# A change to a kernel

A Trainium2 kernel in raw Bass. Each change is traced through the code before it is run; then its result is given, and at the end why.

## The inputs

From the reference program:

~~~python
kernel_name = 'mk_hybrid_d1_jaxref_r8_b0eea7'
~~~

The reference program's inputs, by name, type and shape:

~~~text
L0_attn_a_x: float32 [4, 1024, 128]
L0_attn_a_Wv: float32 [128, 256]
L0_attn_a_bv: float32 [256]
L0_attn_a_Wg: float32 [128, 256]
L0_attn_a_bg: float32 [256]
L0_attn_a_Win: float32 [128, 128]
L0_attn_a_bin_: float32 [128]
L0_attn_a_Wout: float32 [256, 128]
L0_attn_a_bout: float32 [128]
L0_attn_a_g_qq: float32 [128]
L0_attn_a_b_qq: float32 [128]
L0_attn_a_g_qk: float32 [128]
L0_attn_a_b_qk: float32 [128]
L0_attn_a_g_lq: float32 [128]
L0_attn_a_b_lq: float32 [128]
L0_attn_a_g_lk: float32 [128]
L0_attn_a_b_lk: float32 [128]
L0_attn_b_q_w: float32 [16, 64, 128]
L0_attn_b_q_b: float32 [16, 1, 64]
L0_attn_b_k_w: float32 [16, 64, 128]
L0_attn_b_k_b: float32 [16, 1, 64]
L0_attn_b_v_w: float32 [16, 64, 128]
L0_attn_b_v_b: float32 [16, 1, 64]
L0_attn_b_l_w: float32 [128, 1024]
L0_attn_b_l_b: float32 [1, 128]
L0_ffn_Wr: float32 [128, 8]
L0_ffn_W1: float32 [8, 128, 512]
L0_ffn_b1: float32 [8, 512]
L0_ffn_W2: float32 [8, 512, 128]
L0_ffn_b2: float32 [8, 128]
~~~

## The kernel

This version passes the check below. Parts that the changes do not touch are left out, as marked.

~~~python
from contextlib import ExitStack
import concourse.bass as bass
from concourse import mybir
F32 = mybir.dt.float32
F32R = mybir.dt.float32r
BF16 = mybir.dt.bfloat16
U32 = mybir.dt.uint32
I32 = mybir.dt.int32
ALU = mybir.AluOpType
ACT = mybir.ActivationFunctionType
X_AXIS = mybir.AxisListType.X
P = 128
B = 4
S = 1024
T = S // P
HALF = 512
GROUP = 32
INNER = 256
EH = INNER // P
E = 8
CAP = int(S / E * 1.25)
HID = 512
HC = HID // P
SLOTS = E * CAP
ST = SLOTS // P
HEADS = 16
HD = 64
PAIRS = HEADS // 2
EPS = 1e-5
SKIPPED = float(4 * B * SLOTS)
WQ, WK, WV, BQ, BK, BV, WCOLS = 0, P, 2 * P, 3 * P, 3 * P + 1, 3 * P + 2, 4 * P + 2
def bass_hybrid(nc, x, wv, bv, wg, win, wout, bout, cols_a, wr, w1, b1, w2, b2, wqkv, bqk, bvv, wl, bl, out):
    with ExitStack() as keep:
        def sb(name, shape, dt=F32, stack=keep):
            return stack.enter_context(nc.sbuf_tensor(name, shape, dt))
        def sem(name):
            return keep.enter_context(nc.semaphore(name))
        bank = keep.enter_context(nc.psum_tensor("bank", [P, 8, HALF], F32))
        xres = sb("xres", [P, B * T, P])
        xhat = sb("xhat", [P, T, P])
        xhat_r = sb("xhat_r", [P, T, P])
        xT = sb("xT", [P, S])
        ident = sb("ident", [P, P])
        stats = sb("stats", [P, T, 6])
        meanvar = sb("meanvar", [P, T, 2])
        rstd = sb("rstd", [P, T])
# ... lines 47 to 54 left out
        wr_sb = sb("wr_sb", [P, E])
        before = sb("before", [P, P], BF16)
# ... lines 57 to 59 left out
        bl_sb = sb("bl_sb", [P, P])
        bout_sb = sb("bout_sb", [P, P])
        xslots = nc.dram_tensor("xslots", [B * SLOTS, P], F32, kind="Internal").ap()
        yslots = nc.dram_tensor("yslots", [B * SLOTS, P], F32, kind="Internal").ap()
# ... lines 64 to 72 left out
        ln_xhat = sem("ln_xhat")
        ln_tr = sem("ln_tr")
        ln_xT = sem("ln_xT")
        a_xproj, a_gproj, a_vproj, a_lktr = sem("a_xproj"), sem("a_gproj"), sem("a_vproj"), sem("a_lktr")
        a_sq, a_sl, a_kv, a_o, a_out = sem("a_sq"), sem("a_sl"), sem("a_kv"), sem("a_o"), sem("a_out")
        a_xs, a_gs, a_v, a_lkt, a_usq = sem("a_xs"), sem("a_gs"), sem("a_v"), sem("a_lkt"), sem("a_usq")
        a_feat, a_vbias, a_u, a_at = sem("a_feat"), sem("a_vbias"), sem("a_u"), sem("a_at")
        a_state, a_gated, a_res = sem("a_state"), sem("a_gated"), sem("a_res")
        f_lg, f_pos, f_str, f_h, f_y, f_ytr = (sem(n) for n in ("f_lg", "f_pos", "f_str", "f_h", "f_y", "f_ytr"))
        f_sub, f_exp, f_m, f_idx = sem("f_sub"), sem("f_exp"), sem("f_m"), sem("f_idx")
        f_xs, f_ha, f_hd, f_ya, f_ys = (sem(n) for n in ("f_xs", "f_ha", "f_hd", "f_ya", "f_ys"))
        f_sc, f_ld, f_st, f_ga, f_comb = (sem(n) for n in ("f_sc", "f_ld", "f_st", "f_ga", "f_comb"))
# ... lines 85 to 87 left out
        c_ctx, c_out, c_res = sem("c_ctx"), sem("c_out"), sem("c_res")
# ... lines 89 to 91 left out
        def hold(engine, s, value):
            engine.wait_ge(s, value)
            engine.sem_inc(waits, 1)
# ... lines 95 to 99 left out
            def done(self, ins):
                self.n = self.n + 1
                ins.then_inc(self.sem, 1)
            def then(self, ins):
                self.done(ins)
                self.wait()
# ... lines 106 to 113 left out
            c_qk: 2 * T * PAIRS, c_max: 2 * T * PAIRS, c_exp: 2 * T * PAIRS, c_vs: T * PAIRS, c_av: T * PAIRS,
            c_ctx: 2 * PAIRS, c_out: 2 * PAIRS, c_res: 2 * PAIRS,
        }
        def ln_vector(v, step, n, b, xh, bias=None):
            xb = xres[:, bass.ds(b * T, T), :]
            for t in range(T):
                step.done(nc.vector.bn_stats(stats[:, t, :], xres[:, bass.ds(b * T + t, 1), :].rearrange("p a c -> p (a c)")))
            hold(v, dve_step, step.n)
            for t in range(T):
                ins = nc.vector.bn_aggr(meanvar[:, t, :], stats[:, t, :])
            step.then(ins)
            step.then(nc.vector.tensor_scalar(varp[:], meanvar[:, :, 1], EPS, None, ALU.add))
            step.done(nc.vector.tensor_scalar(half_var[:], varp[:], -0.5, None, ALU.mult))
            step.then(nc.vector.tensor_scalar(newton[:].bitcast(I32), varp[:].bitcast(I32), 1, None, ALU.arith_shift_right))
            step.then(nc.vector.tensor_tensor(rstd[:].bitcast(I32), magic[:], newton[:].bitcast(I32), ALU.subtract))
            for _ in range(4):
                step.then(nc.vector.tensor_tensor(newton[:], rstd[:], rstd[:], ALU.mult))
                step.then(nc.vector.tensor_tensor(newton[:], newton[:], half_var[:], ALU.mult))
                step.then(nc.vector.scalar_tensor_tensor(out=rstd[:], in0=newton[:], scalar=1.5, in1=rstd[:],
                                                         op0=ALU.add, op1=ALU.mult))
            v.wait_ge(ln_tr, n * T)
            for t in range(T):
                nc.vector.tensor_scalar(xh[:, t, :], xres[:, bass.ds(b * T + t, 1), :].rearrange("p a c -> p (a c)"),
                                        meanvar[:, t, 0:1], rstd[:, t:t + 1], ALU.subtract, ALU.mult).then_inc(ln_xhat, 1)
            if bias is not None:
                v.wait_ge(ln_xhat, (n + 1) * T)
                step.done(nc.vector.tensor_tensor(xb, xb, bias[:].unsqueeze(1).to_broadcast([P, T, P]), ALU.add))
        def ln_tensor(pe, n, xh):
            for t in range(T):
                pe.wait_ge(ln_xhat, n * T + t + 1)
                nc.tensor.transpose(bank[:, t // 4, (t % 4) * P:(t % 4 + 1) * P], xh[:, t, :], ident[:]).then_inc(ln_tr, 1)
        def ln_scalar(a, n):
            for h in range(2):
                a.wait_ge(ln_tr, n * T + 4 * (h + 1))
                nc.scalar.activation(xT[:, h * HALF:(h + 1) * HALF], bank[:, h, :], ACT.Copy).then_inc(ln_xT, 1)
        def cols(i, n=P):
            return slice(i * n, (i + 1) * n)
        stage_f = keep
# ... lines 152 to 160 left out
        wtok = sb("wtok", [P, 2, T], stack=stage_f)
        wtok_ring = sb("wtok_ring", [P, B, 2 * T], stack=stage_f)
# ... lines 163 to 169 left out
        hT = sb("hT", [P, 2, HC, CAP], stack=stage_f)
        yT = sb("yT", [P, SLOTS], stack=stage_f)
        yg = sb("yg", [P, 2, T, P], stack=stage_f)
        TR = [(2, 0, 4), (3, 4, 8), (4, 8, ST)]
        def over_e(t):
            return t.unsqueeze(2).to_broadcast([P, T, E])
        def route_tensor(pe, m, n):
            ln_tensor(pe, n, xhat_r)
            pe.wait_ge(ln_xT, 2 * n + 2)
            for t in range(T):
                ins = nc.tensor.matmul(bank[:, 0, t * E:(t + 1) * E], xT[:, cols(t)], wr_sb[:], start=True, stop=True)
            ins.then_inc(f_lg, 1)
        def positions(pe, m):
            pe.wait_ge(f_m, m + 1)
            pos = bank[:, 1, 0:T * E].rearrange("p (t e) -> p t e", e=E)
            nc.tensor.matmul(bank[:, 1, 0:T * E], before[:], chosen[:].rearrange("p t e -> p (t e)"), start=True, stop=False)
            for t in range(T - 1):
                ins = nc.tensor.matmul(pos[:, t + 1:T, :], ones[:], chosen[:, t:t + 1, :].to_broadcast([P, T - 1 - t, E]),
                                       start=False, stop=(t == T - 2))
            ins.then_inc(f_pos, 1)
        def experts_tensor(pe, m, between):
            pe.wait_ge(f_ld, 16 * (m + 1))
            for bk, lo, hi in TR:
                for i in range(lo, hi):
                    nc.tensor.transpose(bank[:, bk, cols(i - lo)], slots_sb[:, i, :], ident[:]).then_inc(f_str, 1)
            pe.wait_ge(f_xs, 3 * (m + 1))
            def up(e):
                if e >= 2:
                    pe.wait_ge(f_ha, E * m + e - 1)
                for c in range(HC):
                    ins = nc.tensor.matmul(bank[:, 2 + 2 * (e % 2) + c // 2, cols(c % 2, CAP)], w1_sb[:, e, cols(c)],
                                           xsT[:, cols(e, CAP)], start=True, stop=True)
                    if c % 2:
                        ins.then_inc(f_h, 1)
            def down(e):
                pe.wait_ge(f_ha, E * m + e + 1)
                if e >= 2:
                    pe.wait_ge(f_ya, E * m + e - 1)
                for c in range(HC):
                    ins = nc.tensor.matmul(bank[:, 6 + e % 2, 0:CAP], w2_sb[:, e, c, :], hT[:, e % 2, c, :],
                                           start=(c == 0), stop=(c == HC - 1))
                ins.then_inc(f_y, 1)
            up(0)
            for e in range(1, E):
                up(e)
                down(e - 1)
                if e == 3:
                    between()
            down(E - 1)
            pe.wait_ge(f_ya, E * (m + 1))
            for bk, lo, hi in TR:
                for i in range(lo, hi):
                    nc.tensor.transpose(bank[:, bk, cols(i - lo)], yT[:, cols(i)], ident[:]).then_inc(f_ytr, 1)
        def behind_tensor(pe, m, n, experts):
            route_tensor(pe, m, n)
            if experts:
                experts_tensor(pe, m - 1, lambda: positions(pe, m))
            else:
                positions(pe, m)
        def route_scalar(a, m, n):
            ln_scalar(a, n)
            a.wait_ge(f_sub, m + 1)
            nc.scalar.activation(ex[:], lg[:], ACT.Exp).then_inc(f_exp, 1)
        def experts_scalar(a, m):
            for bk, lo, hi in TR:
                a.wait_ge(f_str, ST * m + hi)
                nc.scalar.activation(xsT[:, lo * P:hi * P], bank[:, bk, 0:(hi - lo) * P], ACT.Copy).then_inc(f_xs, 1)
            def hidden(e):
                if e >= 2:
                    a.wait_ge(f_y, E * m + e - 1)
                for c in range(HC):
                    if c % 2 == 0:
                        a.wait_ge(f_h, 2 * E * m + 2 * e + c // 2 + 1)
                    ins = nc.scalar.activation(hT[:, e % 2, c, :], bank[:, 2 + 2 * (e % 2) + c // 2, cols(c % 2, CAP)],
                                               ACT.Relu, bias=b1_sb[:, e * HC + c:e * HC + c + 1])
                ins.then_inc(f_ha, 1)
            def answer(e):
                a.wait_ge(f_y, E * m + e + 1)
                nc.scalar.activation(yT[:, cols(e, CAP)], bank[:, 6 + e % 2, 0:CAP], ACT.Identity,
                                     bias=b2_sb[:, e:e + 1]).then_inc(f_ya, 1)
            hidden(0)
            for e in range(1, E):
                hidden(e)
                answer(e - 1)
            answer(E - 1)
            for bk, lo, hi in TR:
                a.wait_ge(f_ytr, ST * m + hi)
                nc.scalar.activation(slots_sb[:, lo:hi, :], bank[:, bk, 0:(hi - lo) * P].rearrange("p (t c) -> p t c", c=P),
                                     ACT.Copy).then_inc(f_ys, 1)
        def route_vector(v, step, m, n, b):
            hold(v, f_ld, 16 * m)
            ln_vector(v, step, n, b, xhat_r)
            v.wait_ge(f_lg, m + 1)
            logits = bank[:, 0, 0:T * E].rearrange("p (t e) -> p t e", e=E)
            step.then(nc.vector.tensor_reduce(nmax[:], logits, X_AXIS, ALU.max))
            nc.vector.tensor_tensor(lg[:], logits, over_e(nmax[:]), ALU.subtract).then_inc(f_sub, 1)
            v.wait_ge(f_exp, m + 1)
            step.then(nc.vector.tensor_reduce(rsum[:], ex[:], X_AXIS, ALU.add))
            step.then(nc.vector.reciprocal(rinv[:], rsum[:]))
            step.then(nc.vector.tensor_tensor(pr[:], ex[:], over_e(rinv[:]), ALU.mult))
            p_now = pr
            for k in range(2):
                step.then(nc.vector.tensor_reduce(ptop[:, k, :], p_now[:], X_AXIS, ALU.max))
                step.then(nc.vector.tensor_tensor(eq[:], p_now[:], over_e(ptop[:, k, :]), ALU.is_equal))
                step.then(nc.vector.tensor_tensor(key[:], eq[:], rev[:].unsqueeze(1).to_broadcast([P, T, E]), ALU.mult))
                step.then(nc.vector.tensor_reduce(rk[:], key[:], X_AXIS, ALU.max))
                step.then(nc.vector.tensor_tensor(oh[k][:], key[:], over_e(rk[:]), ALU.is_equal))
                if k == 0:
                    step.then(nc.vector.scalar_tensor_tensor(out=pr2[:], in0=oh[0][:], scalar=-2.0, in1=pr[:],
                                                             op0=ALU.mult, op1=ALU.add))
                    p_now = pr2
            nc.vector.tensor_tensor(chosen[:], oh[0][:], oh[1][:], ALU.add).then_inc(f_m, 1)
            v.wait_ge(f_pos, m + 1)
            pos = bank[:, 1, 0:T * E].rearrange("p (t e) -> p t e", e=E)
            step.done(nc.vector.tensor_scalar(keepmat[:], pos, float(CAP), None, ALU.is_lt))
            step.then(nc.vector.tensor_scalar(tmp[:], pos, float(CAP - 1), None, ALU.min))
            step.then(nc.vector.tensor_tensor(rowmat[:], tmp[:],
                                              rowbase[:, bass.ds(b, 1), :].to_broadcast([P, T, E]), ALU.add))
            for k in range(2):
                step.then(nc.vector.tensor_tensor(tmp[:], oh[k][:], rowmat[:], ALU.mult))
                step.then(nc.vector.tensor_reduce(rowf[:, k, :], tmp[:], X_AXIS, ALU.add))
                step.then(nc.vector.tensor_tensor(tmp[:], oh[k][:], keepmat[:], ALU.mult))
                step.then(nc.vector.tensor_reduce(kept[:, k, :], tmp[:], X_AXIS, ALU.add))
            step.done(nc.vector.tensor_copy(row_ring[:, bass.ds(b, 1), :].rearrange("p a c -> p (a c)"),
                                            rowf[:].rearrange("p k t -> p (k t)")))
            step.then(nc.vector.tensor_scalar(skip[:], kept[:], -SKIPPED, SKIPPED, ALU.mult, ALU.add))
            step.done(nc.vector.tensor_tensor(wtok_ring[:, bass.ds(b, 1), :].rearrange("p a c -> p (a c)"),
                                              ptop[:].rearrange("p k t -> p (k t)"), kept[:].rearrange("p k t -> p (k t)"), ALU.mult))
            nc.vector.tensor_tensor(row_s[:], rowf[:], skip[:], ALU.add).then_inc(f_idx, 1)
        ROUTE_STEPS = 4 + 5 + 1 + 5 + 3 + 8 + 3
        LN_STEPS = T + 1 + 4 + 12
        def combine_vector(v, step, m, b):
            step.then(nc.vector.tensor_copy(wtok[:].rearrange("p k t -> p (k t)"),
                                            wtok_ring[:, bass.ds(b, 1), :].rearrange("p a c -> p (a c)")))
            v.wait_ge(f_ga, 256 * m)
            for k in range(2):
                for t in range(T):
                    xr = xres[:, bass.ds(b * T + t, 1), :].rearrange("p a c -> p (a c)")
                    ins = nc.vector.scalar_tensor_tensor(out=xr, in0=yg[:, k, t, :], scalar=wtok[:, k, t:t + 1], in1=xr,
                                                         op0=ALU.mult, op1=ALU.add)
                    ins.then_inc(f_comb, 1)
                hold(v, f_comb, 2 * T * m + T * (k + 1))
        def scatter(p, m):
            hold(p, f_idx, m + 1)
            for k in range(2):
                for t in range(T):
                    nc.gpsimd.indirect_dma_start(out=xslots[:, :], out_offset=bass.IndirectOffsetOnAxis(ap=row_s[:, k, t:t + 1], axis=0),
                                                 in_=xhat_r[:, t, :], in_offset=None,
                                                 bounds_check=B * SLOTS - 1, oob_is_err=False).then_inc(f_sc, 16)
        def gather(p, step, m, b):
            hold(p, f_comb, 2 * T * m)
# ... lines 321 to 355 left out
        gatedT = sb("gatedT", [P, EH, S], stack=stage_a)
        KV_BANK = [2, 2, 3, 3, 4, 4, 5]
        def a_tensor(pe, r, n):
            ln_tensor(pe, n, xhat)
            pe.wait_ge(f_ys, 3 * max(r - 1, 1) if isinstance(r, int) else 3 * (r - 1))
            for h in range(2):
                pe.wait_ge(ln_xT, 2 * n + h + 1)
                nc.tensor.matmul(bank[:, 2 + h, :], win_sb[:], xT[:, cols(h, HALF)], start=True, stop=True).then_inc(a_xproj, 1)
            for e in range(EH):
                for h in range(2):
                    nc.tensor.matmul(bank[:, 4 + 2 * e + h, :], wg_sb[:, cols(e)], xT[:, cols(h, HALF)],
                                     start=True, stop=True).then_inc(a_gproj, 1)
            for t in range(T):
                if t == 4:
                    pe.wait_ge(a_xs, 2 * r + 2)
                nc.tensor.matmul(bank[:, t // 2, cols(t % 2, INNER)], xT[:, cols(t)], wv_sb[:],
                                 start=True, stop=True).then_inc(a_vproj, 1)
            pe.wait_ge(a_gs, 4 * r + 2)
            pe.wait_ge(a_feat, 4 * r + 1)
            for t in range(T):
                nc.tensor.transpose(bank[:, 4 + t // 4, cols(t % 4)], lkT[:, cols(t)], ident[:]).then_inc(a_lktr, 1)
            pe.wait_ge(a_gs, 4 * r + 4)
            pe.wait_ge(a_feat, 4 * r + 3)
            for t in range(T):
                nc.tensor.matmul(bank[:, 6 + t // 4, cols(t % 4)], qkT[:, cols(t)], qqT[:, cols(t)],
                                 start=True, stop=True).then_inc(a_sq, 1)
            pe.wait_ge(a_feat, 4 * r + 4)
            pe.wait_ge(a_vbias, 4 * r + 2)
# ... lines 384 to 404 left out
                    ins = nc.tensor.matmul(bank[:, 2 + t // 4, cols(t % 4)], gatedT[:, e, cols(t)], wout_sb[:, e, :],
                                           start=(e == 0), stop=(e == EH - 1))
                ins.then_inc(a_out, 1)
        def a_scalar(a, r, n):
            ln_scalar(a, n)
            for h in range(2):
                a.wait_ge(a_xproj, 2 * r + h + 1)
                nc.scalar.activation(base[:, cols(h, HALF)], bank[:, 2 + h, :], ACT.Silu, bias=ca[:, 2:3]).then_inc(a_xs, 1)
            for e in range(EH):
                for h in range(2):
                    a.wait_ge(a_gproj, 4 * r + 2 * e + h + 1)
                    nc.scalar.activation(gateT[:, e, cols(h, HALF)], bank[:, 4 + 2 * e + h, :], ACT.Silu,
                                         bias=ca[:, e:e + 1]).then_inc(a_gs, 1)
            for k in range(4):
                a.wait_ge(a_vbias, 4 * r + k + 1)
                nc.scalar.activation(vact[:, 2 * k:2 * k + 2, :], vpre[:, 2 * k:2 * k + 2, :], ACT.Silu).then_inc(a_v, 1)
            for h in range(2):
                a.wait_ge(a_lktr, T * r + 4 * (h + 1))
                nc.scalar.activation(lk[:, 4 * h:4 * h + 4, :], bank[:, 4 + h, :].rearrange("p (t c) -> p t c", c=P),
                                     ACT.Copy).then_inc(a_lkt, 1)
            for h in range(2):
                a.wait_ge(a_u, 2 * r + h + 1)
                nc.scalar.activation(relu_sq[:, cols(h, HALF)], relu_m[:, cols(h, HALF)], ACT.Square).then_inc(a_usq, 1)
        def a_vector(v, step, r, n, b):
            ln_vector(v, step, n, b, xhat, bout_sb)
            v.wait_ge(a_xs, 2 * r + 2)
            for dst, c in ((lkT, 9), (qkT, 5), (qqT, 3), (lqT, 7)):
                nc.vector.tensor_scalar(dst[:], base[:], ca[:, c:c + 1], ca[:, c + 1:c + 2], ALU.mult, ALU.add).then_inc(a_feat, 1)
            for k in range(4):
                v.wait_ge(a_vproj, T * r + 2 * (k + 1))
                nc.vector.tensor_tensor(vpre[:, 2 * k:2 * k + 2, :], bank[:, k, :].rearrange("p (t c) -> p t c", c=INNER),
                                        bv_sb[:].unsqueeze(1).to_broadcast([P, 2, INNER]), ALU.add).then_inc(a_vbias, 1)
            for h in range(2):
                v.wait_ge(a_sq, T * r + 4 * (h + 1))
                nc.vector.scalar_tensor_tensor(
                    out=relu_m[:, cols(h, HALF)].rearrange("p (t c) -> p t c", c=P),
                    in0=bank[:, 6 + h, :].rearrange("p (t c) -> p t c", c=P), scalar=0.0,
                    in1=m_quad[:].unsqueeze(1).to_broadcast([P, 4, P]), op0=ALU.max, op1=ALU.mult).then_inc(a_u, 1)
            for h in range(2):
                v.wait_ge(a_sl, T * r + 4 * (h + 1))
                step.done(nc.vector.tensor_tensor(
                    lin_m[:, cols(h, HALF)].rearrange("p (t c) -> p t c", c=P),
                    bank[:, h, :].rearrange("p (t c) -> p t c", c=P),
                    m_lin[:].unsqueeze(1).to_broadcast([P, 4, P]), ALU.mult))
            step.wait()
            for h in range(2):
                v.wait_ge(a_usq, 2 * r + h + 1)
                nc.vector.tensor_tensor(attnT[:, cols(h, HALF)], relu_sq[:, cols(h, HALF)], lin_m[:, cols(h, HALF)],
                                        ALU.add).then_inc(a_at, 1)
            for t in range(1, T):
                v.wait_ge(a_kv, 7 * r + min(t + t % 2, T - 1))
                kv = bank[:, KV_BANK[t - 1], cols((t - 1) % 2, INNER)]
                if t == 1:
                    nc.vector.tensor_copy(state[:, t, :], kv).then_inc(a_state, 1)
                else:
                    v.wait_ge(a_state, 7 * r + t - 1)
                    nc.vector.tensor_tensor(state[:, t, :], kv, state[:, t - 1, :], ALU.add).then_inc(a_state, 1)
            for e in range(EH):
                for h in range(2):
                    v.wait_ge(a_o, 2 * T * r + T * e + 4 * (h + 1))
                    nc.vector.tensor_tensor(gatedT[:, e, cols(h, HALF)], bank[:, (6 if e == 0 else 0) + h, :],
                                            gateT[:, e, cols(h, HALF)], ALU.mult).then_inc(a_gated, 1)
            for h in range(2):
                v.wait_ge(a_out, T * r + 4 * (h + 1))
                xr = xres[:, bass.ds(b * T + 4 * h, 4), :]
                nc.vector.tensor_tensor(xr, bank[:, 2 + h, :].rearrange("p (t c) -> p t c", c=P), xr, ALU.add).then_inc(a_res, 1)
            hold(v, a_res, 2 * r + 2)
# ... lines 472 to 485 left out
        SC = [(0, 1), (2, 3)]
        CX = (4, 5)
        PJ = (6, 7)
        SPAN = 2 * T
# ... lines 490 to 518 left out
        def out_vector(v, pi, b, n):
            v.wait_ge(c_out, 2 * pi + n + 1)
            if n == 0:
                v.wait_ge(c_res, 2 * pi)
            xr = xres[:, bass.ds(b * T + 4 * n, 4), :]
            nc.vector.tensor_tensor(xr, bank[:, PJ[n], :].rearrange("p (t c) -> p t c", c=P), xr, ALU.add).then_inc(c_res, 1)
# ... lines 525 to 558 left out
        def scores(pe, par, j, g, first=False):
# ... lines 560 to 578 left out
        def score_max(v, g, s):
            for h in range(2):
                v.wait_ge(c_qk, 2 * g + h + 1)
                nc.vector.tensor_reduce(nmx[:, 2 * s + h:2 * s + h + 1], bank[:, SC[h][0]:SC[h][0] + 2, :],
                                        mybir.AxisListType.XY, ALU.max, negate=True).then_inc(c_max, 1)
        def score_exp(a, g, s):
            for h in range(2):
                a.wait_ge(c_max, 2 * g + h + 1)
                nc.scalar.activation(prob[s][h][:].rearrange("p (n c) -> p n c", c=HALF), bank[:, SC[h][0]:SC[h][0] + 2, :],
                                     ACT.Exp, bias=nmx[:, 2 * s + h:2 * s + h + 1],
                                     accum_out=zsum[:, 2 * s + h:2 * s + h + 1]).then_inc(c_exp, 1)
# ... lines 590 to 596 left out
        def steps_of(g0, pair0):
            for s in range(SPAN):
                yield s, s // T, s % T, g0 + s, pair0 + s // T
# ... lines 600 to 613 left out
        def ctx_evac(a, pi):
            a.wait_ge(c_av, T * (pi + 1))
            a.wait_ge(c_out, 2 * pi)
            for n in range(2):
                nc.scalar.activation(ctxT[:, cols(n, HALF)], bank[:, CX[n], :], ACT.Copy).then_inc(c_ctx, 1)
        def c_body_scalar(a, g0, pair0, first, last):
            for s, par, j, g, pi in steps_of(g0, pair0):
                if j == 0 and not (first and par == 0):
# ... lines 622 to 625 left out
                    if j == 0 or (last and par == 1):
                        a.wait_ge(c_av, g)
                    score_exp(a, g + 1, (j + 1) % 2)
        def c_body_vector(v, step, g0, pair0, b, first, last):
            for s, par, j, g, pi in steps_of(g0, pair0):
                if not (last and s == SPAN - 1):
                    score_max(v, g + 1, (j + 1) % 2)
                if j == 0 and not first:
                    out_vector(v, pi - 2, b, 1)
                if 1 <= j < 7 and not (last and par == 1):
                    proj_lo(v, 1 - par, pi + 1, j - 1)
                if j == T - 1 and not (first and par == 0):
                    out_vector(v, pi - 1, b, 0)
                if not (last and s == SPAN - 1):
                    v.wait_ge(c_av, g)
                    scale_v(v, step, (par + (j + 1) // T) % 2, (j + 1) % T, g + 1)
        MIDDLE = PAIRS // 2 - 2
        def c_tensor(pe, r, n):
            ln_tensor(pe, n, xhat)
            pe.wait_ge(ln_xT, 2 * n + 2)
            pe.wait_ge(f_ys, 3 * (r + B - 1))
            g0, p0 = PAIRS * T * r, PAIRS * r
            for k in range(6):
                project(pe, 0, p0, k)
            pe.wait_ge(c_dup, 32 * (p0 + 1))
            pe.wait_ge(c_pev, 6 * p0 + 4)
            scores(pe, 0, 0, g0, first=True)
            c_body_tensor(pe, g0, p0, 0, True, False)
            with pe.Fori(1, 1 + MIDDLE) as it:
                c_body_tensor(pe, g0 + SPAN * it, p0 + 2 * it, 2 * it, False, False)
            it = 1 + MIDDLE
            c_body_tensor(pe, g0 + SPAN * it, p0 + 2 * it, 2 * it, False, True)
            for h in range(2):
                out_tensor(pe, p0 + PAIRS - 1, PAIRS - 1, h, True)
        def c_scalar(a, r, n):
            ln_scalar(a, n)
            g0, p0 = PAIRS * T * r, PAIRS * r
            for k in range(4):
                proj_hi(a, 0, p0, k)
            score_exp(a, g0, 0)
            c_body_scalar(a, g0, p0, True, False)
            with a.Fori(1, 1 + MIDDLE) as it:
                c_body_scalar(a, g0 + SPAN * it, p0 + 2 * it, False, False)
            it = 1 + MIDDLE
            c_body_scalar(a, g0 + SPAN * it, p0 + 2 * it, False, True)
            ctx_evac(a, p0 + PAIRS - 1)
        def c_vector(v, step, r, n, b):
            ln_vector(v, step, n, b, xhat, bl_sb)
            g0, p0 = PAIRS * T * r, PAIRS * r
            for k in range(6):
                proj_lo(v, 0, p0, k)
            score_max(v, g0, 0)
            scale_v(v, step, 0, 0, g0)
            begin = step.n
            c_body_vector(v, step, g0, p0, b, True, False)
            with v.Fori(1, 1 + MIDDLE) as it:
                step.n = begin + SPAN * it
                c_body_vector(v, step, g0 + SPAN * it, p0 + 2 * it, b, False, False)
            it = 1 + MIDDLE
            step.n = begin + SPAN * it
            c_body_vector(v, step, g0 + SPAN * it, p0 + 2 * it, b, False, True)
            out_vector(v, p0 + PAIRS - 2, b, 1)
            for h in range(2):
                out_vector(v, p0 + PAIRS - 1, b, h)
            hold(v, c_res, 2 * (p0 + PAIRS))
        def stage_pair(sp, pi, pair_row, par):
            hold(sp, c_pev, 6 * (pi - 1))
            sp.dma_start(ws[par][:], wall[:, bass.ds(pair_row, 1), :].rearrange("p a c -> p (a c)")).then_inc(c_stage[par], 16)
        def c_sync(sp, r, pair_loads):
            p0 = PAIRS * r
# ... lines 696 to 706 left out
        ITER_A = [0, 1]
        @block.sync
        def _(sp):
            xv = x.rearrange("(t p) c -> p t c", p=P)
            sp.dma_start(xres[:, 0:T, :], xv[:, 0:T, :]).then_inc(load_x0, 16)
            for dst, src in ((win_sb, win), (ca, cols_a), (wg_sb, wg), (wv_sb, wv)):
                sp.dma_start(dst[:], src).then_inc(load_a, 16)
            sp.dma_start(bout_sb[:], bout.partition_broadcast(P)).then_inc(load_a, 16)
            sp.dma_start(bv_sb[:], bv.partition_broadcast(P)).then_inc(load_a, 16)
            sp.dma_start(wout_sb[:], wout.rearrange("(e p) c -> p e c", p=P)).then_inc(load_a, 16)
            sp.dma_start(xres[:, T:, :], xv[:, T:, :]).then_inc(load_x, 16)
            sp.dma_start(wr_sb[:], wr).then_inc(load_f, 16)
            sp.dma_start(bl_sb[:], bl.partition_broadcast(P)).then_inc(load_f, 16)
            sp.dma_start(b1_sb[:], b1).then_inc(load_f, 16)
            sp.dma_start(b2_sb[:], b2).then_inc(load_f, 16)
            sp.wait_ge(zeroed, ZEROED)
            sp.dma_start(w1_sb[:], w1.rearrange("e p h -> p e h")).then_inc(load_f, 16)
            sp.dma_start(w2_sb[:], w2.rearrange("e (c p) n -> p e c n", p=P)).then_inc(load_f, 16)
            load_slots(sp, 1, 0)
            store_slots(sp, 1, 0)
            with sp.Fori(2, B) as b:
                load_slots(sp, b, b - 1)
                store_slots(sp, b, b - 1)
            sp.wait_ge(a_res, 2 * (B + 1))
            sp.dma_start(wall[:, :, 0:3 * P], wqkv).then_inc(load_c, 16)
            sp.dma_start(wall[:, :, BQ:BQ + 2], bqk).then_inc(load_c, 16)
            sp.dma_start(wall[:, :, BV:BV + P], bvv.partition_broadcast(P)).then_inc(load_c, 16)
            sp.dma_start(wl_sb[:], wl).then_inc(load_c, 16)
            sp.wait_ge(scaled, 1)
            with sp.Fori(0, B) as b:
                c_sync(sp, b + 1, lambda: load_slots(sp, B + b, (b + B - 1) % B))
                store_slots(sp, B + b, (b + B - 1) % B)
            load_slots(sp, 2 * B, B - 1)
            for b in range(B):
                if b == B - 2:
                    store_slots(sp, 2 * B, B - 1)
                sp.wait_ge(f_comb, 2 * T * (B + b + 2))
                sp.dma_start(out[b * S:(b + 1) * S, :].rearrange("(t p) c -> p t c", p=P),
                             xres[:, b * T:(b + 1) * T, :]).then_inc(stored, 16)
            sp.wait_ge(stored, 16 * B)
# ... lines 747 to 793 left out
        def _(a):
            a.wait_ge(consts, 1)
            a.wait_ge(load_a, 112)
            for k in ITER_A:
                a_scalar(a, k + 1, 2 * k + 1)
                route_scalar(a, k + 1, 2 * k + 2)
                if k == 1:
                    a.wait_ge(load_f, 96)
                    experts_scalar(a, k)
            with a.Fori(2, B) as b:
                a_scalar(a, b + 1, 2 * b + 1)
                route_scalar(a, b + 1, 2 * b + 2)
                experts_scalar(a, b)
            with a.Fori(0, B) as b:
                c_scalar(a, b + 1, 2 * (B + b) + 1)
                route_scalar(a, B + b + 1, 2 * (B + b) + 2)
                experts_scalar(a, B + b)
            experts_scalar(a, 2 * B)
        @block.vector
        def _(v):
            v.wait_ge(consts, 1)
            v.wait_ge(load_x0, 16)
            v.wait_ge(load_a, 112)
            step = Steps(v, dve_step)
            for k in ITER_A:
                a_vector(v, step, k + 1, 2 * k + 1, k)
                if k == 0:
                    v.wait_ge(load_x, 16)
                    v.wait_ge(zeroed, ZEROED)
                route_vector(v, step, k + 1, 2 * k + 2, k)
            begin, per = step.n, 2 * LN_STEPS + 3 + ROUTE_STEPS + 1
            with v.Fori(2, B) as b:
                step.n = begin + (b - 2) * per
                a_vector(v, step, b + 1, 2 * b + 1, b)
                route_vector(v, step, b + 1, 2 * b + 2, b)
                combine_vector(v, step, b - 1, b - 2)
            step.n = begin + (B - 2) * per
            v.wait_ge(load_c, 64)
            step.done(nc.vector.tensor_scalar(wall[:, :, WQ:WQ + P], wall[:, :, WQ:WQ + P], HD ** -0.5, None, ALU.mult))
            nc.vector.tensor_scalar(wall[:, :, BQ:BQ + 1], wall[:, :, BQ:BQ + 1], HD ** -0.5, None, ALU.mult).then_inc(scaled, 1)
            begin, per = step.n, 2 * LN_STEPS + 1 + PAIRS * T + ROUTE_STEPS + 1
            with v.Fori(0, B) as b:
                step.n = begin + b * per
                c_vector(v, step, b + 1, 2 * (B + b) + 1, b)
                route_vector(v, step, B + b + 1, 2 * (B + b) + 2, b)
                combine_vector(v, step, B + b - 1, (b + 2) % B)
            step.n = begin + B * per
            combine_vector(v, step, 2 * B - 1, B - 2)
            combine_vector(v, step, 2 * B, B - 1)
        @block.tensor
        def _(pe):
            pe.wait_ge(consts, 1)
            pe.wait_ge(load_a, 112)
            for k in ITER_A:
                a_tensor(pe, k + 1, 2 * k + 1)
                if k == 0:
                    pe.wait_ge(load_f, 96)
                behind_tensor(pe, k + 1, 2 * k + 2, k > 0)
            with pe.Fori(2, B) as b:
                a_tensor(pe, b + 1, 2 * b + 1)
                behind_tensor(pe, b + 1, 2 * b + 2, True)
            with pe.Fori(0, B) as b:
                c_tensor(pe, b + 1, 2 * (B + b) + 1)
                behind_tensor(pe, B + b + 1, 2 * (B + b) + 2, True)
            experts_tensor(pe, 2 * B, lambda: None)
ZEROED = 2 * 16 * (B * ST // T)
def kernel(**inputs):
    import numpy as np
    import concourse.bacc as bacc
    from concourse.bass_utils import run_bass_kernel_spmd
    def get(name):
        return np.asarray(inputs["L0_" + name])
    def attn(name):
        return get("attn_a_" + name)
# ... lines 868 to 880 left out
    args = {n: nc.dram_tensor("in_" + n, a.shape, mybir.dt.from_np(a.dtype), kind="ExternalInput").ap() for n, a in arrays.items()}
    result = nc.dram_tensor("out_x", (B * S, P), F32, kind="ExternalOutput").ap()
# ... lines 883 to 886 left out
~~~

## The check

Each version is built for the chip and then run in the instruction-level simulator with its race detector on. The run must end, and the outputs must be finite and agree with the reference within bounds. A version can fail by a data race, a semaphore race, a deadlock, NaN or inf, wrong values, a read of memory that it has not written, or a refusal by the build. The simulator fills memory that was never written with NaN and refuses most reads of bytes that still belong to an earlier tile.

## Change 1, to the kernel above

~~~diff
--- before.py
+++ after.py
@@ -40,6 +40,7 @@
         xhat = sb("xhat", [P, T, P])
         xhat_r = sb("xhat_r", [P, T, P])
         xT = sb("xT", [P, S])
+        xT_r = sb("xT_r", [P, S])
         ident = sb("ident", [P, P])
         stats = sb("stats", [P, T, 6])
         meanvar = sb("meanvar", [P, T, 2])
@@ -114,8 +115,7 @@
             c_qk: 2 * T * PAIRS, c_max: 2 * T * PAIRS, c_exp: 2 * T * PAIRS, c_vs: T * PAIRS, c_av: T * PAIRS,
             c_ctx: 2 * PAIRS, c_out: 2 * PAIRS, c_res: 2 * PAIRS,
         }
-        def ln_vector(v, step, n, b, xh, bias=None):
-            xb = xres[:, bass.ds(b * T, T), :]
+        def ln_vector(v, step, n, b, xh):
             for t in range(T):
                 step.done(nc.vector.bn_stats(stats[:, t, :], xres[:, bass.ds(b * T + t, 1), :].rearrange("p a c -> p (a c)")))
             hold(v, dve_step, step.n)
@@ -131,21 +131,23 @@
                 step.then(nc.vector.tensor_tensor(newton[:], newton[:], half_var[:], ALU.mult))
                 step.then(nc.vector.scalar_tensor_tensor(out=rstd[:], in0=newton[:], scalar=1.5, in1=rstd[:],
                                                          op0=ALU.add, op1=ALU.mult))
-            v.wait_ge(ln_tr, n * T)
+            if not (isinstance(n, int) and n == 1):
+                v.wait_ge(ln_tr, (n - 1) * T)
             for t in range(T):
                 nc.vector.tensor_scalar(xh[:, t, :], xres[:, bass.ds(b * T + t, 1), :].rearrange("p a c -> p (a c)"),
                                         meanvar[:, t, 0:1], rstd[:, t:t + 1], ALU.subtract, ALU.mult).then_inc(ln_xhat, 1)
-            if bias is not None:
-                v.wait_ge(ln_xhat, (n + 1) * T)
-                step.done(nc.vector.tensor_tensor(xb, xb, bias[:].unsqueeze(1).to_broadcast([P, T, P]), ALU.add))
-        def ln_tensor(pe, n, xh):
+        def bias_vector(v, step, n, b, bias):
+            xb = xres[:, bass.ds(b * T, T), :]
+            v.wait_ge(ln_xhat, (n + 1) * T)
+            step.done(nc.vector.tensor_tensor(xb, xb, bias[:].unsqueeze(1).to_broadcast([P, T, P]), ALU.add))
+        def ln_tensor(pe, n, xh, bk):
             for t in range(T):
                 pe.wait_ge(ln_xhat, n * T + t + 1)
-                nc.tensor.transpose(bank[:, t // 4, (t % 4) * P:(t % 4 + 1) * P], xh[:, t, :], ident[:]).then_inc(ln_tr, 1)
-        def ln_scalar(a, n):
+                nc.tensor.transpose(bank[:, bk + t // 4, (t % 4) * P:(t % 4 + 1) * P], xh[:, t, :], ident[:]).then_inc(ln_tr, 1)
+        def ln_scalar(a, n, dst, bk):
             for h in range(2):
                 a.wait_ge(ln_tr, n * T + 4 * (h + 1))
-                nc.scalar.activation(xT[:, h * HALF:(h + 1) * HALF], bank[:, h, :], ACT.Copy).then_inc(ln_xT, 1)
+                nc.scalar.activation(dst[:, h * HALF:(h + 1) * HALF], bank[:, bk + h, :], ACT.Copy).then_inc(ln_xT, 1)
         def cols(i, n=P):
             return slice(i * n, (i + 1) * n)
         stage_f = keep
@@ -170,14 +172,14 @@
         hT = sb("hT", [P, 2, HC, CAP], stack=stage_f)
         yT = sb("yT", [P, SLOTS], stack=stage_f)
         yg = sb("yg", [P, 2, T, P], stack=stage_f)
+        LN_ROUTE, LN_MAIN = 0, 5
         TR = [(2, 0, 4), (3, 4, 8), (4, 8, ST)]
         def over_e(t):
             return t.unsqueeze(2).to_broadcast([P, T, E])
-        def route_tensor(pe, m, n):
-            ln_tensor(pe, n, xhat_r)
+        def logits_tensor(pe, m, n):
             pe.wait_ge(ln_xT, 2 * n + 2)
             for t in range(T):
-                ins = nc.tensor.matmul(bank[:, 0, t * E:(t + 1) * E], xT[:, cols(t)], wr_sb[:], start=True, stop=True)
+                ins = nc.tensor.matmul(bank[:, 0, t * E:(t + 1) * E], xT_r[:, cols(t)], wr_sb[:], start=True, stop=True)
             ins.then_inc(f_lg, 1)
         def positions(pe, m):
             pe.wait_ge(f_m, m + 1)
@@ -187,7 +189,7 @@
                 ins = nc.tensor.matmul(pos[:, t + 1:T, :], ones[:], chosen[:, t:t + 1, :].to_broadcast([P, T - 1 - t, E]),
                                        start=False, stop=(t == T - 2))
             ins.then_inc(f_pos, 1)
-        def experts_tensor(pe, m, between):
+        def experts_tensor(pe, m, beside):
             pe.wait_ge(f_ld, 16 * (m + 1))
             for bk, lo, hi in TR:
                 for i in range(lo, hi):
@@ -213,24 +215,52 @@
             for e in range(1, E):
                 up(e)
                 down(e - 1)
-                if e == 3:
-                    between()
+                beside(e)
             down(E - 1)
             pe.wait_ge(f_ya, E * (m + 1))
             for bk, lo, hi in TR:
                 for i in range(lo, hi):
                     nc.tensor.transpose(bank[:, bk, cols(i - lo)], yT[:, cols(i)], ident[:]).then_inc(f_ytr, 1)
-        def behind_tensor(pe, m, n, experts):
-            route_tensor(pe, m, n)
-            if experts:
-                experts_tensor(pe, m - 1, lambda: positions(pe, m))
+        def behind_tensor(pe, m, n, with_experts):
+            def beside(e):
+                if e == 3:
+                    ln_tensor(pe, n, xhat_r, LN_ROUTE)
+                if e == 5:
+                    logits_tensor(pe, m, n)
+            if with_experts:
+                experts_tensor(pe, m - 1, beside)
             else:
-                positions(pe, m)
-        def route_scalar(a, m, n):
-            ln_scalar(a, n)
+                beside(3)
+                beside(5)
+            ln_tensor(pe, n + 1, xhat, LN_MAIN)
+            positions(pe, m)
+        def last_behind_tensor(pe, m, n):
+            def beside(e):
+                if e == 3:
+                    positions(pe, m)
+            ln_tensor(pe, n, xhat_r, LN_ROUTE)
+            logits_tensor(pe, m, n)
+            experts_tensor(pe, m - 1, beside)
+        def probs_scalar(a, m):
             a.wait_ge(f_sub, m + 1)
             nc.scalar.activation(ex[:], lg[:], ACT.Exp).then_inc(f_exp, 1)
-        def experts_scalar(a, m):
+        def behind_scalar(a, m, n, with_experts):
+            def beside(e):
+                if e == 3:
+                    ln_scalar(a, n, xT_r, LN_ROUTE)
+                if e == 6:
+                    probs_scalar(a, m)
+            if with_experts:
+                experts_scalar(a, m - 1, beside)
+            else:
+                beside(3)
+                beside(6)
+            ln_scalar(a, n + 1, xT, LN_MAIN)
+        def last_behind_scalar(a, m, n):
+            ln_scalar(a, n, xT_r, LN_ROUTE)
+            probs_scalar(a, m)
+            experts_scalar(a, m - 1, lambda e: None)
+        def experts_scalar(a, m, beside):
             for bk, lo, hi in TR:
                 a.wait_ge(f_str, ST * m + hi)
                 nc.scalar.activation(xsT[:, lo * P:hi * P], bank[:, bk, 0:(hi - lo) * P], ACT.Copy).then_inc(f_xs, 1)
@@ -251,14 +281,16 @@
             for e in range(1, E):
                 hidden(e)
                 answer(e - 1)
+                beside(e)
             answer(E - 1)
             for bk, lo, hi in TR:
                 a.wait_ge(f_ytr, ST * m + hi)
                 nc.scalar.activation(slots_sb[:, lo:hi, :], bank[:, bk, 0:(hi - lo) * P].rearrange("p (t c) -> p t c", c=P),
                                      ACT.Copy).then_inc(f_ys, 1)
-        def route_vector(v, step, m, n, b):
+        def route_norm_vector(v, step, m, n, b):
             hold(v, f_ld, 16 * m)
             ln_vector(v, step, n, b, xhat_r)
+        def route_vector(v, step, m, b):
             v.wait_ge(f_lg, m + 1)
             logits = bank[:, 0, 0:T * E].rearrange("p (t e) -> p t e", e=E)
             step.then(nc.vector.tensor_reduce(nmax[:], logits, X_AXIS, ALU.max))
@@ -298,17 +330,21 @@
             nc.vector.tensor_tensor(row_s[:], rowf[:], skip[:], ALU.add).then_inc(f_idx, 1)
         ROUTE_STEPS = 4 + 5 + 1 + 5 + 3 + 8 + 3
         LN_STEPS = T + 1 + 4 + 12
+        def combine_tiles(v, step, m, b, k, tiles):
+            if k == 0 and tiles[0] == 0:
+                step.then(nc.vector.tensor_copy(wtok[:].rearrange("p k t -> p (k t)"),
+                                                wtok_ring[:, bass.ds(b, 1), :].rearrange("p a c -> p (a c)")))
+                hold(v, f_ga, 256 * m)
+            if k == 1 and tiles[0] == 0:
+                hold(v, f_comb, 2 * T * m + T)
+            for t in tiles:
+                xr = xres[:, bass.ds(b * T + t, 1), :].rearrange("p a c -> p (a c)")
+                nc.vector.scalar_tensor_tensor(out=xr, in0=yg[:, k, t, :], scalar=wtok[:, k, t:t + 1], in1=xr,
+                                               op0=ALU.mult, op1=ALU.add).then_inc(f_comb, 1)
         def combine_vector(v, step, m, b):
-            step.then(nc.vector.tensor_copy(wtok[:].rearrange("p k t -> p (k t)"),
-                                            wtok_ring[:, bass.ds(b, 1), :].rearrange("p a c -> p (a c)")))
-            v.wait_ge(f_ga, 256 * m)
             for k in range(2):
-                for t in range(T):
-                    xr = xres[:, bass.ds(b * T + t, 1), :].rearrange("p a c -> p (a c)")
-                    ins = nc.vector.scalar_tensor_tensor(out=xr, in0=yg[:, k, t, :], scalar=wtok[:, k, t:t + 1], in1=xr,
-                                                         op0=ALU.mult, op1=ALU.add)
-                    ins.then_inc(f_comb, 1)
-                hold(v, f_comb, 2 * T * m + T * (k + 1))
+                combine_tiles(v, step, m, b, k, range(T))
+            hold(v, f_comb, 2 * T * (m + 1))
         def scatter(p, m):
             hold(p, f_idx, m + 1)
             for k in range(2):
@@ -356,15 +392,17 @@
         gatedT = sb("gatedT", [P, EH, S], stack=stage_a)
         KV_BANK = [2, 2, 3, 3, 4, 4, 5]
         def a_tensor(pe, r, n):
-            ln_tensor(pe, n, xhat)
-            pe.wait_ge(f_ys, 3 * max(r - 1, 1) if isinstance(r, int) else 3 * (r - 1))
+            if not (isinstance(r, int) and r <= 2):
+                pe.wait_ge(f_ys, 3 * (r - 1))
             for h in range(2):
                 pe.wait_ge(ln_xT, 2 * n + h + 1)
                 nc.tensor.matmul(bank[:, 2 + h, :], win_sb[:], xT[:, cols(h, HALF)], start=True, stop=True).then_inc(a_xproj, 1)
+            pe.wait_ge(ln_xT, 2 * n + 2)
             for e in range(EH):
                 for h in range(2):
                     nc.tensor.matmul(bank[:, 4 + 2 * e + h, :], wg_sb[:, cols(e)], xT[:, cols(h, HALF)],
                                      start=True, stop=True).then_inc(a_gproj, 1)
+            pe.wait_ge(f_idx, r)
             for t in range(T):
                 if t == 4:
                     pe.wait_ge(a_xs, 2 * r + 2)
@@ -405,8 +443,7 @@
                     ins = nc.tensor.matmul(bank[:, 2 + t // 4, cols(t % 4)], gatedT[:, e, cols(t)], wout_sb[:, e, :],
                                            start=(e == 0), stop=(e == EH - 1))
                 ins.then_inc(a_out, 1)
-        def a_scalar(a, r, n):
-            ln_scalar(a, n)
+        def a_scalar(a, r):
             for h in range(2):
                 a.wait_ge(a_xproj, 2 * r + h + 1)
                 nc.scalar.activation(base[:, cols(h, HALF)], bank[:, 2 + h, :], ACT.Silu, bias=ca[:, 2:3]).then_inc(a_xs, 1)
@@ -426,7 +463,7 @@
                 a.wait_ge(a_u, 2 * r + h + 1)
                 nc.scalar.activation(relu_sq[:, cols(h, HALF)], relu_m[:, cols(h, HALF)], ACT.Square).then_inc(a_usq, 1)
         def a_vector(v, step, r, n, b):
-            ln_vector(v, step, n, b, xhat, bout_sb)
+            bias_vector(v, step, n, b, bout_sb)
             v.wait_ge(a_xs, 2 * r + 2)
             for dst, c in ((lkT, 9), (qkT, 5), (qqT, 3), (lqT, 7)):
                 nc.vector.tensor_scalar(dst[:], base[:], ca[:, c:c + 1], ca[:, c + 1:c + 2], ALU.mult, ALU.add).then_inc(a_feat, 1)
@@ -626,7 +663,7 @@
                     if j == 0 or (last and par == 1):
                         a.wait_ge(c_av, g)
                     score_exp(a, g + 1, (j + 1) % 2)
-        def c_body_vector(v, step, g0, pair0, b, first, last):
+        def c_body_vector(v, step, g0, pair0, b, first, last, m=None, b_comb=None):
             for s, par, j, g, pi in steps_of(g0, pair0):
                 if not (last and s == SPAN - 1):
                     score_max(v, g + 1, (j + 1) % 2)
@@ -639,9 +676,10 @@
                 if not (last and s == SPAN - 1):
                     v.wait_ge(c_av, g)
                     scale_v(v, step, (par + (j + 1) // T) % 2, (j + 1) % T, g + 1)
+                if last and par == 1:
+                    combine_tiles(v, step, m, b_comb, j // 4, [2 * (j % 4), 2 * (j % 4) + 1])
         MIDDLE = PAIRS // 2 - 2
         def c_tensor(pe, r, n):
-            ln_tensor(pe, n, xhat)
             pe.wait_ge(ln_xT, 2 * n + 2)
             pe.wait_ge(f_ys, 3 * (r + B - 1))
             g0, p0 = PAIRS * T * r, PAIRS * r
@@ -657,8 +695,7 @@
             c_body_tensor(pe, g0 + SPAN * it, p0 + 2 * it, 2 * it, False, True)
             for h in range(2):
                 out_tensor(pe, p0 + PAIRS - 1, PAIRS - 1, h, True)
-        def c_scalar(a, r, n):
-            ln_scalar(a, n)
+        def c_scalar(a, r):
             g0, p0 = PAIRS * T * r, PAIRS * r
             for k in range(4):
                 proj_hi(a, 0, p0, k)
@@ -669,8 +706,8 @@
             it = 1 + MIDDLE
             c_body_scalar(a, g0 + SPAN * it, p0 + 2 * it, False, True)
             ctx_evac(a, p0 + PAIRS - 1)
-        def c_vector(v, step, r, n, b):
-            ln_vector(v, step, n, b, xhat, bl_sb)
+        def c_vector(v, step, r, n, b, b_comb):
+            bias_vector(v, step, n, b, bl_sb)
             g0, p0 = PAIRS * T * r, PAIRS * r
             for k in range(6):
                 proj_lo(v, 0, p0, k)
@@ -683,7 +720,7 @@
                 c_body_vector(v, step, g0 + SPAN * it, p0 + 2 * it, b, False, False)
             it = 1 + MIDDLE
             step.n = begin + SPAN * it
-            c_body_vector(v, step, g0 + SPAN * it, p0 + 2 * it, b, False, True)
+            c_body_vector(v, step, g0 + SPAN * it, p0 + 2 * it, b, False, True, r + B - 2, b_comb)
             out_vector(v, p0 + PAIRS - 2, b, 1)
             for h in range(2):
                 out_vector(v, p0 + PAIRS - 1, b, h)
@@ -794,56 +831,66 @@
         def _(a):
             a.wait_ge(consts, 1)
             a.wait_ge(load_a, 112)
+            ln_scalar(a, 1, xT, LN_MAIN)
             for k in ITER_A:
-                a_scalar(a, k + 1, 2 * k + 1)
-                route_scalar(a, k + 1, 2 * k + 2)
+                a_scalar(a, k + 1)
                 if k == 1:
                     a.wait_ge(load_f, 96)
-                    experts_scalar(a, k)
+                behind_scalar(a, k + 1, 2 * k + 2, k > 0)
             with a.Fori(2, B) as b:
-                a_scalar(a, b + 1, 2 * b + 1)
-                route_scalar(a, b + 1, 2 * b + 2)
-                experts_scalar(a, b)
-            with a.Fori(0, B) as b:
-                c_scalar(a, b + 1, 2 * (B + b) + 1)
-                route_scalar(a, B + b + 1, 2 * (B + b) + 2)
-                experts_scalar(a, B + b)
-            experts_scalar(a, 2 * B)
+                a_scalar(a, b + 1)
+                behind_scalar(a, b + 1, 2 * b + 2, True)
+            with a.Fori(0, B - 1) as b:
+                c_scalar(a, b + 1)
+                behind_scalar(a, B + b + 1, 2 * (B + b) + 2, True)
+            c_scalar(a, B)
+            last_behind_scalar(a, 2 * B, 4 * B)
+            experts_scalar(a, 2 * B, lambda e: None)
         @block.vector
         def _(v):
             v.wait_ge(consts, 1)
             v.wait_ge(load_x0, 16)
             v.wait_ge(load_a, 112)
             step = Steps(v, dve_step)
+            ln_vector(v, step, 1, 0, xhat)
             for k in ITER_A:
                 a_vector(v, step, k + 1, 2 * k + 1, k)
                 if k == 0:
                     v.wait_ge(load_x, 16)
                     v.wait_ge(zeroed, ZEROED)
-                route_vector(v, step, k + 1, 2 * k + 2, k)
+                route_norm_vector(v, step, k + 1, 2 * k + 2, k)
+                ln_vector(v, step, 2 * k + 3, k + 1, xhat)
+                route_vector(v, step, k + 1, k)
             begin, per = step.n, 2 * LN_STEPS + 3 + ROUTE_STEPS + 1
             with v.Fori(2, B) as b:
                 step.n = begin + (b - 2) * per
                 a_vector(v, step, b + 1, 2 * b + 1, b)
-                route_vector(v, step, b + 1, 2 * b + 2, b)
                 combine_vector(v, step, b - 1, b - 2)
+                route_norm_vector(v, step, b + 1, 2 * b + 2, b)
+                ln_vector(v, step, 2 * b + 3, (b + 1) % B, xhat)
+                route_vector(v, step, b + 1, b)
             step.n = begin + (B - 2) * per
             v.wait_ge(load_c, 64)
             step.done(nc.vector.tensor_scalar(wall[:, :, WQ:WQ + P], wall[:, :, WQ:WQ + P], HD ** -0.5, None, ALU.mult))
             nc.vector.tensor_scalar(wall[:, :, BQ:BQ + 1], wall[:, :, BQ:BQ + 1], HD ** -0.5, None, ALU.mult).then_inc(scaled, 1)
             begin, per = step.n, 2 * LN_STEPS + 1 + PAIRS * T + ROUTE_STEPS + 1
-            with v.Fori(0, B) as b:
+            with v.Fori(0, B - 1) as b:
                 step.n = begin + b * per
-                c_vector(v, step, b + 1, 2 * (B + b) + 1, b)
-                route_vector(v, step, B + b + 1, 2 * (B + b) + 2, b)
-                combine_vector(v, step, B + b - 1, (b + 2) % B)
-            step.n = begin + B * per
+                c_vector(v, step, b + 1, 2 * (B + b) + 1, b, (b + 2) % B)
+                route_norm_vector(v, step, B + b + 1, 2 * (B + b) + 2, b)
+                ln_vector(v, step, 2 * (B + b) + 3, b + 1, xhat)
+                route_vector(v, step, B + b + 1, b)
+            step.n = begin + (B - 1) * per
+            c_vector(v, step, B, 4 * B - 1, B - 1, 1)
+            route_norm_vector(v, step, 2 * B, 4 * B, B - 1)
+            route_vector(v, step, 2 * B, B - 1)
             combine_vector(v, step, 2 * B - 1, B - 2)
             combine_vector(v, step, 2 * B, B - 1)
         @block.tensor
         def _(pe):
             pe.wait_ge(consts, 1)
             pe.wait_ge(load_a, 112)
+            ln_tensor(pe, 1, xhat, LN_MAIN)
             for k in ITER_A:
                 a_tensor(pe, k + 1, 2 * k + 1)
                 if k == 0:
@@ -852,10 +899,12 @@
             with pe.Fori(2, B) as b:
                 a_tensor(pe, b + 1, 2 * b + 1)
                 behind_tensor(pe, b + 1, 2 * b + 2, True)
-            with pe.Fori(0, B) as b:
+            with pe.Fori(0, B - 1) as b:
                 c_tensor(pe, b + 1, 2 * (B + b) + 1)
                 behind_tensor(pe, B + b + 1, 2 * (B + b) + 2, True)
-            experts_tensor(pe, 2 * B, lambda: None)
+            c_tensor(pe, B, 4 * B - 1)
+            last_behind_tensor(pe, 2 * B, 4 * B)
+            experts_tensor(pe, 2 * B, lambda e: None)
 ZEROED = 2 * 16 * (B * ST // T)
 def kernel(**inputs):
     import numpy as np
~~~

### Trace

1. The diff, hunk by hunk.
- `xT_r`: a new [P, S] F32 SBUF buffer, 4 KiB per partition.
- `ln_vector`: loses its bias and waits `(n - 1) * T` on `ln_tr`, nothing at n = 1. `bias_vector` is split out. `ln_tensor` and `ln_scalar` take a bank, and `ln_scalar` also a destination.
- `LN_ROUTE, LN_MAIN = 0, 5`: banks 0-1 and 5-6. `logits_tensor` reads `xT_r`.
- `experts_tensor`: calls `beside(e)`. `behind_tensor` starts with the experts, runs route LN at e = 3, logits at e = 5, then the next LN and `positions`. `last_behind_tensor` keeps the LN first.
- Scalar: LN and Exp inside the experts at e = 3 and e = 6.
- `combine_tiles`: also called from the last C body; `hold` on `f_ga`.
- `a_tensor`: LN removed, `f_ys` skipped for r <= 2, waits `ln_xT` 2n+2 and `f_idx` r added.
- `c_tensor`, `c_scalar`, `c_vector`: LN moved out. Engine programs: first LN hoisted, C loop peeled by one.

2. Do the LN counts still fit? The first main LN is n = 1 and PE waits `n * T + t + 1`, so the counters are offset by one batch. Transposes of n end at (n+1)*T. `xhat` and `xhat_r` alternate, so writing for n requires n-2, which ends at (n-1)*T. For n = 2 that is T, already present. For n = 3 it is 2T, the transposes of n = 1. The wait closes reuse of `xhat`, and `hold(v, f_ld, 16 * m)` still precedes `xhat_r`.

3. Is xres ready when LN runs early? A loop, b = 2 combines m = 1 on batch 0 and b = 3 combines m = 2 on batch 1, then runs LN n = 9 on batch 0. C loop b = 0 combines m = 3 on batch 2, then LN reads batch 1. C b = 1 combines m = 4 on batch 3, then LN reads batch 2; its own `hold(v, f_comb, 2 * T * m + T)` at j = 4 covers the end of m = 3. C b = 2 reads batch 3 likewise. The peeled trip has m = 6 on batch 1. These orders hold.

4. Does `step.n` agree with `per`? An A trip has two LNs, bias 1 plus two `lin_m`, ROUTE_STEPS and one wtok copy, as before. In C the wtok copy moves into the last body but is still one per trip. After the last trip `begin + (B - 1) * per` matches the B - 1 loop trips. The counts agree.

5. Do the expert indices match? At k = 1, m = 2, so both PE and Scalar run experts 1. A loop: b = 2, 3 give 2, 3. C loop: 4, 5, 6. Then 7 and 8. `f_ys` in `a_tensor` at r = 3 needs 6: three existing plus experts 1. At r <= 2 no experts have run, so skipping is harmless.

6. Could the vector order deadlock? Scalar at e = 6 waits `f_sub` m+1; Vector reaches it after `ln_vector(n + 1)`, whose `ln_tr` wait is for n - 1, and after `f_lg` from PE at e = 5, fed by the LN at e = 3 on both engines. No cycle appears there. Combine now precedes route, so it needs gather m-2 ahead of scatter m in the GpSimd program; that program is among the lines left out and is not guessed at.

7. PSUM for the moved LNs. Bank 0 and 1 route transposes wait `ln_xhat`, which Vector issues after `hold(v, a_res, 2 * r + 2)`; Vector's reads of banks 0-1 precede it. Banks 5 and 6 for the next LN come after `pe.wait_ge(f_ya, E * (m + 1))`, after all hidden and answer reads. The V projection into banks 0-1 waits `f_idx` r, the end of the previous route. The gate projection into banks 5-6 waits `ln_xT` 2n+2. These are ordered.

8. What did the old first LN in `behind_tensor` protect? Previously `route_tensor` ran `ln_tensor(pe, n, xhat_r)` before the experts. Its `pe.wait_ge(ln_xhat, ...)` was met only after Vector's `hold(v, a_res, 2 * r + 2)`. Now, at k = 1, PE goes from `a_tensor` straight to `experts_tensor(pe, 1, beside)`.

9. The end of `a_tensor` writes `bank[:, 2 + t // 4, cols(t % 4)]`, banks 2 and 3, with `ins.then_inc(a_out, 1)`, and no wait follows. Vector then reads them: `v.wait_ge(a_out, T * r + 4 * (h + 1))` and `nc.vector.tensor_tensor(xr, bank[:, 2 + h, :]..., xr, ALU.add).then_inc(a_res, 1)`. For r = 2, h = 1 waits 24, the last out projection.

10. PE's next lines are `pe.wait_ge(f_ld, 16 * (m + 1))` with m = 1, value 32, then transposes with `TR = [(2, 0, 4), (3, 4, 8), (4, 8, ST)]`: banks 2 and 3. Could `f_ld` carry the order? It reports the load of batch m = 1's slots, fed by `scatter(p, 1)` from `f_idx` of route 1. Vector issued that route before `a_vector` of r = 2, so the data dependency does not involve `a_res` of r = 2. Part of `load_slots` is left out, but no printed line ties it to `a_res`, and Vector itself waits for the same load (`hold(v, f_ld, 16 * m)`, m = 2) only after the adds.

11. Could PE's own order or timing close it? PE order only sequences the writes. The reader is another engine, and the Trainium skill's PSUM page says the hardware neither arbitrates nor stalls when TensorE and VectorE meet in one bank and quadrant; it raises a collision, so a semaphore must guard the bank. The only wait inside the experts that reaches Vector is the LN at e = 3, after ten transposes and several up and down matmuls. The transposes of slots 4-7 into bank 3 are therefore unordered with the residual add, and those of slots 0-3 into bank 2 likewise.

12. The same gap in C: `out_vector` reads `PJ` banks 6 and 7, and `down(0)` writes bank 6 at e = 1, `down(1)` bank 7 at e = 2, waiting only `f_ha` from Scalar. Vector's `hold(v, c_res, ...)` reaches PE only at e = 3. The peeled C trip uses `last_behind_tensor`, which puts the LN first and keeps that order.

13. Other faults weighed: SBUF growth is 4 KiB with a total that cannot be formed; `xT_r` is written by `ln_scalar(a, n, xT_r, LN_ROUTE)` before the logits wait `ln_xT`. The first fault met is at k = 1, the expert transposes into banks 2 and 3 against the vector residual add. A missing order of this kind is reported by the race detector regardless of values, so a data race is forecast ahead of any wrong result.

Verdict before the run: it fails with a data race (chance of passing: 8 in 100).

### Result

The version failed with a data race.

~~~text
PsumBankConflict: PSUM bank conflict (core 0): DVE READ(bank) and the earlier PE WRITE(bank) both use PSUM bank 2, partitions 0-31, and nothing orders them: the earlier instruction is PE instruction #225 and engine DVE is only synchronized with PE instructions through #214.
Prior Instruction I-7278 :  PE Matmult out=[dt.float32@bank_set+1280:[[4096, 128], [1, 128]]] in=[dt.float32@ident_set:[[128, 128], [1, 128]], dt.float32@slots_sb_set+256:[[1280, 128], [1, 128]]] start_tensor_calc=True stop_tensor_calc=True is_transpose=True tile_size=(128, 128) tile_position=(0, 0)  update:S[f_str]++1
Current Instruction I-3225 : DVE TensorTensor wait:S[a_out]>=20 out=[dt.float32@xres_set+1024:[[4096, 128], [1, 512]]] in=[dt.float32@bank_set+1024:[[4096, 128], [1, 512]], dt.float32@xres_set+1024:[[4096, 128], [1, 512]]] op=AluOpType.add  update:S[a_res]++1
~~~

## Trying a fix

Steps 9 to 11 found this fault: DVE's a_out>=20 is r = 2, h = 0, reading bank_set+1024 (bank 2). PE #225 transposes slots_sb_set+256 into bank_set+1280; DVE is synchronized only through #214. PE must wait for a_res, and, for step 12's twin on banks 6 and 7, for c_res.

~~~diff
--- before.py
+++ after.py
@@ -444,4 +444,5 @@
                                            start=(e == 0), stop=(e == EH - 1))
                 ins.then_inc(a_out, 1)
+            pe.wait_ge(a_res, 2 * r + 2)
         def a_scalar(a, r):
             for h in range(2):
@@ -696,4 +697,5 @@
             for h in range(2):
                 out_tensor(pe, p0 + PAIRS - 1, PAIRS - 1, h, True)
+            pe.wait_ge(c_res, 2 * (p0 + PAIRS))
         def c_scalar(a, r):
             g0, p0 = PAIRS * T * r, PAIRS * r
~~~

Both waits use the counts that Vector itself holds at the end of a batch, so the expert writes follow every residual read. Vector reaches those counts from work PE has already issued, and later increments need later PE work, so neither wait adds a cycle or a semaphore race. The main risk is a fault hidden behind this one: Vector now combines before it routes, and the GpSimd order of gather and scatter is left out, so a deadlock there stays possible. Chance of passing: 66 in 100.

The patched version passed the check.

The simulated run reported no race, and no fault of the GpSimd order, which the forecast feared, appeared behind it; the patched version was not run on a chip. The patch cures the fault. It gives up overlap of the first expert transposes with the residual adds. The `c_res` hunk was not tested alone and is not proven; its wait could stand before `down(0)`, the first expert write to bank 6.

## Why change 1 failed

The rule comes from the Trainium skill's PSUM page: two engines on one bank and quadrant need a semaphore between them, whatever columns they touch. Before the change, `route_tensor` stood ahead of the experts, and its `ln_xhat` wait could be met only after Vector's `hold(v, a_res, 2 * r + 2)`.

A run on a chip could go wrong, depending on timing: overlapping accesses raise `PSUM_COLLISION` and can return wrong data, and an early transpose overwrites the projection still to be added.

The trace in hindsight. Steps 8 to 11 decided it, and they hold: the layer norm that left the front of the experts, banks 2 and 3, k = 1, and the `f_ld` wait that does not cover the add. The first run stopped at the h = 0 partner of the 24 that step 9 computed for h = 1.

Step 12's second fault, `out_vector` on banks 6 and 7 against `down(0)` and `down(1)`, was never reported by a run. The patched version has a `c_res` wait for it, tried only together with the `a_res` wait. Whether that fault could occur also rests on lines of `c_sync` and `load_slots` that are left out, since the `f_ld` wait stands before the experts. Step 6 left the GpSimd order open, and the patched version ran to its end with that order unchanged. Step 10 noted that part of `load_slots` is unseen; the message settles that for this pair, since the transpose ran before Vector's read, so the load that PE waited for had not waited for that add.

To carry over. When a block that begins with a cross-engine wait is moved later on an engine's queue, check which accesses of other engines that wait also ordered, and whether the instructions now in front touch memory that those accesses still use. In PSUM the same bank and quadrant is enough, whatever the columns.
